# A change to a kernel

A Trainium2 kernel in Tile. Each change is traced through the code before it is run; then its result is given, and at the end why.

## The inputs

From the reference program:

~~~python
kernel_name = 'mk_prb_d2_jaxref_r8_4bf721'
~~~

The reference program's inputs, by name, type and shape:

~~~text
L0_attn_x: float32 [2, 1024, 512]
L0_attn_Wqkv: float32 [512, 384]
L0_attn_bqkv: float32 [384]
L0_attn_Wo: float32 [128, 512]
L0_attn_bo: float32 [512]
L0_ffn_W_res: float32 [16, 512]
L0_ffn_W_pre: float32 [4, 512]
L0_ffn_W_post: float32 [4, 512]
L0_ffn_H_res_base: float32 [4, 4]
L0_ffn_H_pre_base: float32 [4]
L0_ffn_H_post_base: float32 [4]
L0_ffn_gate: float32 [1]
L0_ffn_W_branch: float32 [128, 128]
L1_attn_Wq: float32 [4096, 512]
L1_attn_Wk_down: float32 [256, 512]
L1_attn_Wv_down: float32 [256, 512]
L1_attn_Wk_up: float32 [1024, 256]
L1_attn_Wv_up: float32 [1024, 256]
L1_attn_Wo: float32 [512, 4096]
L1_ffn_weight: float32 [512, 512]
L1_ffn_lora_A: float32 [8, 512, 16]
L1_ffn_lora_B: float32 [8, 16, 512]
L1_ffn_gw1: float32 [32, 512]
L1_ffn_gb1: float32 [32]
L1_ffn_ln_gamma: float32 [32]
L1_ffn_ln_beta: float32 [32]
L1_ffn_gw2: float32 [8, 32]
L1_ffn_gb2: float32 [8]
~~~

## The kernel

This version passes the check below.

~~~python
import math
from contextlib import ExitStack
import concourse.bass as bass
import concourse.tile as tile
from concourse import mybir
from concourse._compat import with_exitstack
F16 = mybir.dt.float16
F32 = mybir.dt.float32
AF = mybir.ActivationFunctionType
ALU = mybir.AluOpType
AX = mybir.AxisListType
PSUM = bass.MemoryType.PSUM
P = 128
S = 1024
NB = 2
NT = S // P
H = 512
NC = H // P
NH = 32
NG = 8
NEG = -1.0e30
CAPACITY = 768.0
LN_EPS = 1e-5
RMS_EPS = 1.1920929e-07
FB, HB, PB, LB = 6, 4, 3, 3
POOL_ROWS = ()
LP = (0, 1)
SK0, SKN, MX0, PH = 0, 128, 18, 16
PSCALE = 16384.0
@with_exitstack
def tile_model(ctx: ExitStack, tc: tile.TileContext, out: bass.AP, a: dict):
    nc = tc.nc
    V, A, G = nc.vector, nc.scalar, nc.gpsimd
    const = ctx.enter_context(tc.tile_pool(name="const", bufs=1))
    sb = ctx.enter_context(tc.tile_pool(name="sb", bufs=2))
    ps = ctx.enter_context(tc.tile_pool(name="ps", bufs=2, space=PSUM))
    count = [0]
    def T(tag, shape, dt=F32, bufs=None):
        count[0] += 1
        kw = {} if bufs is None else {"bufs": bufs}
        return sb.tile(shape, dt, tag=tag, name=f"{tag}_{count[0]}", **kw)
    def C(name, shape, dt=F32):
        return const.tile(shape, dt, tag=name, name=name)
    def PP(shape=(P, 512)):
        count[0] += 1
        return ps.tile(list(shape), F32, tag="pp", name=f"pp_{count[0]}", bufs=3)
    def bc(ap, axis, n):
        return ap.unsqueeze(axis).to_broadcast(
            [*ap.shape[:axis], n, *ap.shape[axis:]])
    PASSES = ((0, 0), (0, 1), (1, 0))
    def mm3(dst, pairs):
        n = len(pairs)
        for i, (lhs, rhs) in enumerate(pairs):
            for j, (l, r) in enumerate(PASSES):
                nc.tensor.matmul(dst, lhs(l), rhs(r),
                                 start=(i == 0 and j == 0),
                                 stop=(i == n - 1 and j == 2))
    def split_pool(stage, hl_hi, hl_lo, scale):
        G.tensor_scalar(stage, stage, scale, 1.0, ALU.mult, ALU.mult)
        G.tensor_scalar(hl_hi, stage, 1.0, 1.0, ALU.mult, ALU.mult)
        G.tensor_tensor(hl_lo, stage, hl_hi, ALU.subtract)
    def split_dve(src, hl_hi, hl_lo, scale):
        V.tensor_scalar(hl_hi, src, scale, None, ALU.mult)
        V.scalar_tensor_tensor(hl_lo, src, scale, hl_hi, ALU.mult, ALU.subtract)
    def evac(src, hl_hi, hl_lo, scale):
        A.activation(hl_hi, src, AF.Copy, scale=scale)
        return V.scalar_tensor_tensor(hl_lo, src, scale, hl_hi, ALU.mult, ALU.subtract)
    A.preload_act_table_set("natural_log_exp_and_others")
    mask = C("mask", [P, 512])
    G.memset(mask, 0.0)
    G.affine_select(mask[:, 384:512], mask[:, 384:512], [[-1, P]],
                    ALU.is_ge, NEG, base=0, channel_multiplier=1)
    ones = C("ones", [P, P], F16)
    G.memset(ones, 1.0)
    pm = C("pm", [P, 8])
    for e in range(8):
        G.memset(pm[:, e:e + 1], 8.0 - e)
    def bcast_rows(name, src, n):
        t = C(name, [P, n])
        nc.sync.dma_start(t, src.partition_broadcast(P))
        return t
    acc = {}
    def load_x(b):
        for t in range(NT):
            acc[b, t] = C(f"acc{b}_{t}", [P, H])
            nc.sync.dma_start(acc[b, t], a["x"][(b * NT + t) * P:(b * NT + t + 1) * P, :])
    load_x(0)
    w0 = T("cmp", [P, NC * 2 * S], F16, bufs=1)
    cut = [0]
    def part0(*shape):
        n = math.prod(shape)
        v = w0[:, cut[0]:cut[0] + n]
        cut[0] += n
        return v
    wqk0 = part0(NC, 2, 256).rearrange("p (c l n) -> p c l n", c=NC, l=2)
    wv0 = part0(NC, 2, 152).rearrange("p (c l n) -> p c l n", c=NC, l=2)
    wb0 = part0(2, P).rearrange("p (l n) -> p l n", l=2)
    wo0 = part0(2, H).rearrange("p (l n) -> p l n", l=2)
    st_v = T("P", [P, NC, 152], bufs=PB)
    nc.sync.dma_start(st_v[:, :, 0:128], a["Wqkv"][:, 256:384].rearrange("(c p) n -> p c n", p=P))
    nc.sync.dma_start(st_v[:, :, 128:152], a["Wcat"].rearrange("(c p) n -> p c n", p=P))
    base24 = bcast_rows("base24", a["base"], 24)
    st_qk = T("P", [P, NC, 256], bufs=PB)
    nc.sync.dma_start(st_qk, a["Wqkv"][:, 0:256].rearrange("(c p) n -> p c n", p=P))
    bqkv = C("bqkv", [P, 3])
    nc.sync.dma_start(bqkv, a["bqkv"].rearrange("(t p) -> p t", p=P))
    st_o = T("P", [P, 5 * P], bufs=PB)
    nc.sync.dma_start(st_o[:, 0:P], a["Wbranch"])
    nc.sync.dma_start(st_o[:, P:], a["Wo0"])
    bo_st = T("f2k", [1, H], bufs=FB)
    nc.sync.dma_start(bo_st, a["bo"].unsqueeze(0))
    gate = bcast_rows("gate", a["gate"], 1)
    load_x(1)
    gb1 = bcast_rows("gb1", a["gb1"], 32)
    gam = bcast_rows("gam", a["ln_gamma"], 32)
    bet = bcast_rows("bet", a["ln_beta"], 32)
    gb2 = bcast_rows("gb2", a["gb2"], 8)
    gw2 = bcast_rows("gw2", a["gw2"], 256)
    bo = C("bo", [1, 2, H], F16)
    row = C("row", [1, P], F16)
    G.memset(row, 32.0)
    gs = C("gs", [P, 2])
    def split_w0a():
        evac(st_v[:, :, 128:152], wv0[:, :, 0, 128:152], wv0[:, :, 1, 128:152], 256.0)
        evac(st_v[:, :, 0:128], wv0[:, :, 0, 0:128], wv0[:, :, 1, 0:128], 8.0)
    def split_w0b():
        evac(st_qk, wqk0[:, :, 0, :], wqk0[:, :, 1, :], 8.0)
        A.activation(bqkv, bqkv, AF.Copy, scale=32.0)
        split_pool(st_o[:, 0:P], wb0[:, 0], wb0[:, 1], 32.0)
        split_pool(st_o[:, P:], wo0[:, 0], wo0[:, 1], 32.0)
        split_pool(bo_st, bo[:, 0], bo[:, 1], 32.0)
        A.activation(gs[:, 1:2], gate, AF.Exp, scale=-1.0)
        V.tensor_scalar(gs[:, 0:1], gs[:, 1:2], 1.0, 4.0, ALU.add, ALU.mult)
        V.reciprocal(gs[:, 0:1], gs[:, 0:1])
        V.tensor_tensor(gs[:, 1:2], gs[:, 1:2], gs[:, 0:1], ALU.mult)
    last_pool, last_row = [None], [None]
    def rsqrt(y, ve, tag):
        t = T(tag, list(ve.shape), bufs=2)
        A.activation(t, ve, AF.Ln)
        A.activation(y, t, AF.Exp, scale=-0.5)
        V.tensor_tensor(t, y, y, ALU.mult)
        V.tensor_tensor(t, t, ve, ALU.mult)
        V.tensor_scalar(t, t, -0.5, 1.5, ALU.mult, ALU.add)
        V.tensor_tensor(y, y, t, ALU.mult)
    def layernorm(b, tag):
        mv = C(f"mv{tag}{b}", [P, NT, 2])
        rs = C(f"rs{tag}{b}", [P, 3, NT])
        return mv, rs
    def layernorm_tiles(b, mv, rs, ts):
        ve = T("ve", [P, NT], bufs=2)
        sl = slice(ts[0], ts[-1] + 1)
        for t in ts:
            st = T("bnst", [P, 6], bufs=2)
            V.bn_stats(st, acc[b, t])
            V.bn_aggr(mv[:, t, :], st)
        V.tensor_scalar(ve[:, sl], mv[:, sl, 1], LN_EPS, None, ALU.add)
        rsqrt(rs[:, 0, sl], ve[:, sl], "rs")
        V.tensor_scalar(rs[:, 2, sl], rs[:, 0, sl], 4.0, None, ALU.mult)
        V.scalar_tensor_tensor(rs[:, 1, sl], mv[:, sl, 0], -1.0, rs[:, 2, sl],
                               ALU.mult, ALU.mult)
    def normed_T(b, mv, rs, t, dst, pool):
        xn = T("f2k", [P, NC, P], bufs=FB)
        xf = xn.rearrange("p c d -> p (c d)")
        hl = T("h2k", [P, NC, 2, P], F16, bufs=HB)
        if pool:
            G.tensor_scalar(xf, acc[b, t], rs[:, 2, t:t + 1], rs[:, 1, t:t + 1], ALU.mult, ALU.add)
        else:
            V.tensor_scalar(xf, acc[b, t], rs[:, 2, t:t + 1], rs[:, 1, t:t + 1], ALU.mult, ALU.add)
        A.activation(hl[:, :, 0, :], xn, AF.Copy)
        eng = G if pool else V
        lo = eng.tensor_tensor(hl[:, :, 1, :], xn, hl[:, :, 0, :], ALU.subtract)
        if pool:
            last_pool[0] = lo
        nc.sync.dma_start_transpose(dst, hl.rearrange("p c l d -> p (c l d)"))
    def proj_T(w, xT, half):
        p = PP()
        sl = slice(4 * half, 4 * half + 4)
        mm3(p, [(lambda l, c=c: w(c, l), lambda r, c=c: xT[:, sl, 2 * c + r, :])
                for c in range(NC)])
        return p
    def rows_scores(Q, K, i, causal):
        W = P * (i + 1) if causal else S
        pieces = [(0, W)] if W <= 512 else [(0, W // 2), (W // 2, W // 2)]
        got = []
        for o, w in pieces:
            count[0] += 1
            pt = ps.tile([P, 512], F32, tag="s", name=f"s_{count[0]}", bufs=3)
            mm3(pt[:, :w], [(lambda l: Q[:, l, i * P:(i + 1) * P],
                             lambda r: K[:, r, o:o + w])])
            got.append((o, w, pt))
        return got
    def rows_exp(pieces, causal, scale):
        W = pieces[-1][0] + pieces[-1][1]
        Pm = T("P", [P, S], bufs=PB)
        nm = T("nm", [P, 2], bufs=4)
        last = None
        for k, (o, w, pt) in enumerate(pieces):
            first = 1.0e30 if last is None else last
            if causal and o + w == W:
                last_row[0] = V.tensor_tensor_reduce(Pm[:, o:o + w], pt[:, :w], mask[:, 512 - w:],
                                       -scale, first, ALU.add, ALU.min,
                                       nm[:, k:k + 1])
            else:
                last_row[0] = V.tensor_scalar(Pm[:, o:o + w], pt[:, :w], -scale, first,
                                ALU.mult, ALU.min, accum_out=nm[:, k:k + 1])
            last = nm[:, k:k + 1]
        r = T("r", [P, 2], bufs=4)
        A.activation(Pm[:, :W], Pm[:, :W], AF.Exp, bias=last, scale=-1.0,
                     accum_out=r[:, 0:1])
        return Pm, r, W
    def rows_hi(Pm, r, W, pool):
        V.reciprocal(r[:, 1:2], r[:, 0:1])
        V.tensor_scalar(r[:, 1:2], r[:, 1:2], PSCALE, None, ALU.mult)
        hl = T("Phl", [P, NT, 2, P], F16, bufs=LB)
        p3 = Pm[:, :W].rearrange("p (j k) -> p j k", k=P)
        if pool:
            A.activation(Pm[:, :W], Pm[:, :W], AF.Copy, scale=r[:, 1:2])
            A.activation(hl[:, :W // P, 0, :], p3, AF.Copy)
        else:
            A.activation(hl[:, :W // P, 0, :], p3, AF.Copy, scale=r[:, 1:2])
        return hl
    def rows_lo(Pm, r, W, pool, hl, dst):
        n = W // P
        p3 = Pm[:, :W].rearrange("p (j k) -> p j k", k=P)
        if pool:
            G.tensor_tensor(hl[:, :n, 1, :], p3, hl[:, :n, 0, :], ALU.subtract)
        else:
            V.scalar_tensor_tensor(hl[:, :n, 1, :], p3, r[:, 1:2], hl[:, :n, 0, :],
                                   ALU.mult, ALU.subtract)
        nc.sync.dma_start_transpose(dst[:, 0:2 * n, :],
                                    hl[:, :n].rearrange("p j l k -> p (j l k)"))
    pending = []
    def row_step(Q, K, i, causal, scale, dst, pool):
        if Q is not None:
            pieces = rows_scores(Q, K, i, causal)
        if pending:
            *what, d = pending.pop()
            old = (*what, rows_hi(*what), d)
        else:
            old = None
        if Q is not None:
            pending.append((*rows_exp(pieces, causal, scale), pool, dst()))
        if old:
            rows_lo(*old)
    def attn_out(Vh, PT, half, causal):
        count[0] += 1
        p = ps.tile([P, 4, P], F32, tag="av", name=f"av_{count[0]}", bufs=2)
        nj = 4 * half + 4 if causal else NT
        for j in range(nj):
            q0 = max(0, j - 4 * half) if causal else 0
            for k, (l, r) in enumerate(PASSES):
                nc.tensor.matmul(p[:, q0:, :], Vh(j, l), PT[:, q0:, 2 * j + r, :],
                                 start=(j == 0 and k == 0),
                                 stop=(j == nj - 1 and k == 2))
        return p
    SC0 = 1.0 / (math.sqrt(128.0) * 1024.0)
    logit, Hm = {}, {}
    def front0(b):
        mv, rs = layernorm(b, "a")
        xT = T("xT", [P, NT, 2 * NC, P], F16, bufs=1)
        layernorm_tiles(b, mv, rs, range(NT))
        if b == 0:
            split_w0a()
        for t in range(NT):
            normed_T(b, mv, rs, t, xT[:, t], b == 1 or t % 2 == 1)
        ms = T("rms", [P, NT], bufs=2)
        V.tensor_tensor(ms, rs[:, 0], rs[:, 0], ALU.mult)
        V.tensor_tensor(ms, ms, mv[:, :, 1], ALU.mult)
        V.tensor_scalar(ms, ms, RMS_EPS, None, ALU.add)
        rf = T("rf", [P, NT], bufs=2)
        rsqrt(rf, ms, "rs")
        V.tensor_scalar(rf, rf, 1.0 / 1024.0, None, ALU.mult)
        lg = C(f"lg{b}", [P, NT, 24])
        Vh = T("V", [P, NT, 2, P], F16, bufs=2)
        for t in range(NT):
            p = PP()
            mm3(p[:, :152], [(lambda l, c=c: xT[:, t, 2 * c + l, :],
                              lambda r, c=c: wv0[:, c, r, :]) for c in range(NC)])
            evac(p[:, 0:128], Vh[:, t, 0, :], Vh[:, t, 1, :], 1.0)
            V.scalar_tensor_tensor(lg[:, t, :], p[:, 128:152], rf[:, t:t + 1], base24,
                                   ALU.mult, ALU.add)
        logit[b] = lg
        hh = C(f"hh{b}", [P, NT, 2, 4])
        l4 = lg[:, :, 16:24].rearrange("p t (k n) -> p t k n", k=2)
        h4 = hh
        mx = T("hmx", [P, NT, 2], bufs=1)
        V.tensor_reduce(mx, l4, AX.X, ALU.max)
        V.tensor_tensor(h4, l4, bc(mx, 3, 4), ALU.subtract)
        A.activation(h4, h4, AF.Exp)
        V.tensor_reduce(mx, h4, AX.X, ALU.add)
        V.reciprocal(mx, mx)
        V.tensor_tensor(h4, h4, bc(mx, 3, 4), ALU.mult)
        V.tensor_scalar(hh[:, :, 1, :], hh[:, :, 1, :], 1.0 / 128.0, None, ALU.mult)
        if b == 0:
            split_w0b()
        Q = T("Q", [P, 2, S], F16, bufs=2)
        K = T("K", [P, 2, S], F16, bufs=2)
        for half in range(2):
            sl = slice(512 * half, 512 * half + 512)
            for k, dst in ((0, Q), (1, K)):
                p = proj_T(lambda c, l: wqk0[:, c, l, k * P:(k + 1) * P], xT, half)
                A.activation(dst[:, 0, sl], p, AF.Identity, bias=bqkv[:, k:k + 1])
                V.scalar_tensor_tensor(dst[:, 1, sl], p, bqkv[:, k:k + 1],
                                       dst[:, 0, sl], ALU.add, ALU.subtract)
        return Q, K, Vh, xT, hh, rs
    def branch0(b, xT, hh):
        y4s = []
        for t in range(NT):
            p = PP((P, 4, P))
            for n in range(4):
                mm3(p[:, n], [(lambda l: xT[:, t, 2 * n + l, :], lambda r: wb0[:, r, :])])
            y4 = T("AO", [P, 4, P], bufs=8)
            for n in range(4):
                A.activation(y4[:, n], p[:, n], AF.Copy, scale=hh[:, t, 0, n:n + 1])
            y4s.append(y4)
        return y4s
    def branch0_add(b, t, y4, hh):
        G.tensor_tensor(y4[:, 0:2], y4[:, 0:2], y4[:, 2:4], ALU.add)
        y = T("y", [P, P], bufs=2)
        G.tensor_tensor(y, y4[:, 0], y4[:, 1], ALU.add)
        G.tensor_tensor(y4, bc(y, 1, 4), bc(hh[:, t, 1, :], 2, P), ALU.mult)
        af = acc[b, t]
        G.tensor_tensor(af, af, y4.rearrange("p i c -> p (i c)"), ALU.add)
    def attn0(b, Q, K, Vh):
        for half in range(2):
            PT = T("PTb", [P, 4, 2 * NT, P], F16, bufs=1)
            for i in range(4 * half, 4 * half + 4):
                row_step(Q, K, i, False, SC0, lambda: PT[:, i % 4], i % 2 in LP)
            row_step(None, None, None, None, None, None, None)
            p = attn_out(lambda j, l: Vh[:, j, l, :], PT, half, False)
            p = p.rearrange("p a b -> p (a b)")
            ao = T("f2k", [P, 512], bufs=FB)
            bv = bqkv[:, 2:3]
            V.tensor_scalar(ao, p, 1.0 / PSCALE, bv, ALU.mult, ALU.add)
            hl = T("wo", [P, 2, 512], F16, bufs=4)
            split_dve(ao, hl[:, 0], hl[:, 1], 1.0)
            for q in range(4):
                t = 4 * half + q
                p = PP()
                for r in range(2):
                    nc.tensor.matmul(p, row, bo[:, r], start=(r == 0), stop=False)
                for k, (l, r) in enumerate(PASSES):
                    nc.tensor.matmul(p, hl[:, l, q * P:(q + 1) * P], wo0[:, r, :],
                                     start=False, stop=(k == 2))
                V.scalar_tensor_tensor(acc[b, t], p, 1.0 / 1024.0, acc[b, t],
                                       ALU.mult, ALU.add)
    def sinkhorn(b, lg):
        Z = T("Z", [P, NT, 4, 4], bufs=1)
        Kt = T("Kt", [P, NT, 4, 4], bufs=1)
        M = T("M", [P, NT, 4, 4], bufs=1)
        aa = T("aa", [P, NT, 4], bufs=1)
        bb = T("bb", [P, NT, 4], bufs=1)
        f2 = lambda x: x.rearrange("p t i j -> p (t i) j")
        f1 = lambda x: x.rearrange("p t i -> p (t i)")
        cols = lambda x: x.rearrange("p t i j -> p t j i")
        def over_i(x):
            return bc(x, 2, 4)
        def over_j(x):
            return bc(f1(x), 2, 4)
        V.tensor_scalar(Z.rearrange("p t i j -> p t (i j)"), lg[:, :, 0:16], 10.0, None, ALU.mult)
        yield
        V.tensor_reduce(aa, Z, AX.X, ALU.max)
        V.tensor_tensor(f2(Z), f2(Z), over_j(aa), ALU.subtract)
        A.activation(M, Z, AF.Exp)
        V.tensor_reduce(aa, M, AX.X, ALU.add)
        A.activation(aa, aa, AF.Ln)
        V.tensor_tensor(f2(Z), f2(Z), over_j(aa), ALU.subtract)
        V.tensor_reduce(bb, cols(Z), AX.X, ALU.max)
        V.tensor_tensor(Z, Z, over_i(bb), ALU.subtract)
        A.activation(M, Z, AF.Exp)
        V.tensor_reduce(bb, cols(M), AX.X, ALU.add)
        A.activation(bb, bb, AF.Ln)
        V.tensor_tensor(Z, Z, over_i(bb), ALU.subtract)
        A.activation(Kt, Z, AF.Exp)
        yield
        fresh = True
        for it in range(1, 50):
            if fresh:
                V.tensor_reduce(aa, Kt, AX.X, ALU.add)
            else:
                V.tensor_tensor(M, Kt, over_i(bb), ALU.mult)
                V.tensor_reduce(aa, M, AX.X, ALU.add)
            fresh = False
            V.reciprocal(aa, aa)
            V.tensor_tensor(f2(M), f2(Kt), over_j(aa), ALU.mult)
            V.tensor_reduce(bb, cols(M), AX.X, ALU.add)
            V.reciprocal(bb, bb)
            if it == 25:
                A.activation(aa, aa, AF.Ln)
                A.activation(bb, bb, AF.Ln)
                V.tensor_tensor(f2(Z), f2(Z), over_j(aa), ALU.add)
                V.tensor_tensor(Z, Z, over_i(bb), ALU.add)
                A.activation(Kt, Z, AF.Exp)
                fresh = True
            yield
        V.tensor_tensor(M, M, over_i(bb), ALU.mult)
        Hm[b] = C(f"Hm{b}", [P, NT, 4, 4])
        V.tensor_scalar(Hm[b], M, gs[:, 0:1], None, ALU.mult)
        for n in range(4):
            V.tensor_scalar(Hm[b][:, :, n, n], Hm[b][:, :, n, n], gs[:, 1:2], None, ALU.add)
    def mix0(b, t, rs, pool):
        xr = T("f2k", [P, H], bufs=FB)
        nc.sync.dma_start(xr, a["x"][(b * NT + t) * P:(b * NT + t + 1) * P, :])
        G.tensor_scalar(xr, xr, rs[:, 2, t:t + 1], rs[:, 1, t:t + 1], ALU.mult, ALU.add)
        for j in range(NC):
            xj = xr[:, j * P:(j + 1) * P]
            if pool:
                m = T("f2k", [P, H], bufs=FB)
                for i in range(NC):
                    A.activation(m[:, i * P:(i + 1) * P], xj, AF.Copy, scale=Hm[b][:, t, i, j:j + 1])
                G.tensor_tensor(acc[b, t], acc[b, t], m, ALU.add)
                continue
            for i in range(NC):
                d = acc[b, t][:, i * P:(i + 1) * P]
                V.scalar_tensor_tensor(d, xj, Hm[b][:, t, i, j:j + 1], d, ALU.mult, ALU.add)
    SC1 = 1.0 / (math.sqrt(128.0) * 128.0)
    xT1, cmp, last_lat = {}, {}, [None]
    def lat_weights():
        wl = T("PTa", [P, 4, 2, NC, P], F16, bufs=1)
        for mc in range(4):
            st = T("f2k", [P, NC, P], bufs=FB)
            nc.gpsimd.dma_start(st, a["Wlat"][mc])
            split_pool(st, wl[:, mc, 0], wl[:, mc, 1], 32.0)
        return wl
    def lat_block(b, wl, th):
        p = proj_T(lambda c, l: wl[:, l, c, :], xT1[b], th)
        return p
    def lat_evac(b, mc, th, p):
        cm = cmp[b]
        for hh in range(2):
            h = 2 * mc + hh
            for par in range(2):
                src = p[hh * 64:hh * 64 + 64, :].rearrange("p (m a e) -> p e a m", a=4, e=2)[:, par]
                dst = cm[par * 64:par * 64 + 64, :, :, h * P + 64 * th:h * P + 64 * th + 64]
                last_lat[0] = evac(src, dst[:, :, 0, :], dst[:, :, 1, :], 0.125)
    def latents(b, wl=None):
        cmp[b] = T("cmp", [P, NC, 2, S], F16, bufs=1)
        if wl is not None:
            for th in range(2):
                for mc in range(4):
                    lat_evac(b, mc, th, lat_block(b, wl[:, mc], th))
            return
        for mc in range(4):
            st = T("f2k", [P, NC, P], bufs=FB)
            nc.gpsimd.dma_start(st, a["Wlat"][mc])
            w1 = T("wq", [P, 2, NC, P], F16, bufs=2)
            split_pool(st, w1[:, 0], w1[:, 1], 32.0)
            for th in range(2):
                lat_evac(b, mc, th, lat_block(b, w1, th))
    def load_w(tag, src, scale, bufs):
        st = T("f2k", [P, 512], bufs=FB)
        nc.gpsimd.dma_start(st, src)
        hl = T(tag, [P, 2, 512], F16, bufs=bufs)
        split_pool(st, hl[:, 0], hl[:, 1], scale)
        return hl
    def kv(b, g):
        w = load_w("h2k", a["Wup"][g], 32.0, HB).rearrange("p l (s c d) -> p l s c d", s=2, c=2)
        cm = cmp[b]
        K = T("K", [P, 2, S], F16, bufs=2)
        for half in range(2):
            sl = slice(512 * half, 512 * half + 512)
            p = PP()
            mm3(p, [(lambda l, c=c: w[:, l, 0, c, :],
                     lambda r, c=c: cm[:, c, r, sl]) for c in range(2)])
            evac(p, K[:, 0, sl], K[:, 1, sl], 1.0 / 64.0)
        Vh = T("V", [P, 2, NT, P], F16, bufs=2)
        for half in range(2):
            p = PP((P, 4, P))
            for q in range(4):
                t = 4 * half + q
                mm3(p[:, q], [(lambda l, c=c: cm[:, 2 + c, l, t * P:(t + 1) * P],
                               lambda r, c=c: w[:, r, 1, c, :]) for c in range(2)])
            sl = slice(4 * half, 4 * half + 4)
            evac(p, Vh[:, 0, sl], Vh[:, 1, sl], 1.0 / 64.0)
        return K, Vh
    def qproj_w(b, h):
        return load_w("wq", a["Wq"][h], 32.0, 2).rearrange("p l (c d) -> p l c d", c=NC)
    def qproj(b, w, Q, half):
        p = proj_T(lambda c, l: w[:, l, c, :], xT1[b], half)
        sl = slice(512 * half, 512 * half + 512)
        evac(p, Q[:, 0, sl], Q[:, 1, sl], 0.125)
    def wo_block(b, t, AOs, wos, last):
        p = PP()
        q0 = (t % 4) * P
        mm3(p, [(lambda l, q=q: AOs[q][:, l, q0:q0 + P],
                 lambda r, q=q: wos[q][:, r, :]) for q in range(4)])
        V.scalar_tensor_tensor(acc[b, t], p, 1.0 / 256.0, acc[b, t], ALU.mult, ALU.add)
        if last:
            nc.scalar.dma_start(out[(b * NT + t) * P:(b * NT + t + 1) * P, :], acc[b, t])
    def head_av(Vh, PT, half):
        p = attn_out(lambda j, l: Vh[:, l, j, :], PT, half, True)
        ao = T("AO", [P, 2, 512], F16, bufs=8)
        evac(p.rearrange("p a b -> p (a b)"), ao[:, 0], ao[:, 1], 1.0 / PSCALE)
        return ao
    def layer1_attn(extra):
        N = NB * NH
        fill = {}
        def at(h, s, f):
            h, s = h + s // NT, s % NT
            fill.setdefault((h, s), []).append(f)
        kvs, Qs, PTs, AOs, wos, qw = {}, {}, {}, {}, {}, {}
        def load_q(h):
            qw[h] = qproj_w(h // NH, h % NH)
        def q_half(h, half):
            if half == 0:
                Qs[h] = T("Q", [P, 2, S], F16, bufs=2)
            qproj(h // NH, qw[h], Qs[h], half)
        def av(h, half):
            AOs[h, half] = head_av(kvs[h // 4][1], PTs[h, half], half)
        def load_wo(h):
            n = h % NH
            wos[h] = load_w("wo", a["WoT"][n * P:(n + 1) * P, :], 32.0, 4)
        def wo(g, t):
            hs = range(4 * g, 4 * g + 4)
            wo_block(g // NG, t, [AOs[h, t // 4] for h in hs], [wos[h] for h in hs],
                     g % NG == NG - 1)
        def kv_next(g):
            kvs[g] = kv(g // NG, g % NG)
        kv_next(0)
        load_q(0)
        q_half(0, 0)
        q_half(0, 1)
        load_q(1)
        for h in range(N):
            new = (h + 1) % NH == 0
            if h + 2 < N:
                at(h, 6, lambda h=h: load_q(h + 2))
            if h + 1 < N:
                at(h, 6 if new else 1, lambda h=h: q_half(h + 1, 0))
                at(h, 7 if new else 4, lambda h=h: q_half(h + 1, 1))
            at(h, 7, lambda h=h: av(h, 0))
            at(h, 12, lambda h=h: av(h, 1))
            if h % 4 == 2 and h + 2 < N:
                at(h, 12 if h % NH == NH - 2 else 3, lambda h=h: kv_next(h // 4 + 1))
            if h % 4 == 3:
                g = h // 4
                for t in range(4):
                    at(h, 8 + t, lambda g=g, t=t: wo(g, t))
                for t in range(4):
                    at(h, 13 + t, lambda g=g, t=t: wo(g, 4 + t))
                for q in range(4):
                    at(h, 4 - q, lambda q=q, g=g: load_wo(4 * g + q))
        for k, fs in extra.items():
            fill[k] = fs + fill.get(k, [])
        for h in range(N + 2):
            for s in range(NT):
                if h < N:
                    if s == 0:
                        PTs[h, 0] = T("PTa", [P, 4, NT, P], F16, bufs=1)
                    if s == 4:
                        PTs[h, 1] = T("PTb", [P, 4, 2 * NT, P], F16, bufs=1)
                    row_step(Qs[h], kvs[h // 4][0], s, True, SC1,
                             lambda: PTs[h, s // 4][:, s % 4], s in POOL_ROWS and h < PH)
                elif pending:
                    row_step(None, None, None, None, None, None, None)
                for f in fill.pop((h, s), []):
                    f()
        assert not fill
    ohs, wts = {}, {}
    def gating_w():
        st = T("f2k", [P, NC, 32], bufs=FB)
        nc.gpsimd.dma_start(st, a["gw1T"])
        hl = C("gw1", [P, NC, 2, 32], F16)
        split_dve(st, hl[:, :, 0, :], hl[:, :, 1, :], 32.0)
        return hl
    def gating(b, gw1, xts):
        p = PP((P, NT, 32))
        for t in range(NT):
            xt = xts(t)
            mm3(p[:, t], [(lambda l, c=c: xt[:, 2 * c + l, :],
                           lambda r, c=c: gw1[:, c, r, :]) for c in range(NC)])
        h = T("f2k", [P, NT, 32], bufs=FB)
        sq = T("f2k", [P, NT, 32], bufs=FB)
        m = T("gm", [P, NT], bufs=1)
        rs = T("grs", [P, NT], bufs=1)
        V.scalar_tensor_tensor(h, p, 1.0 / 128.0, bc(gb1, 1, NT), ALU.mult, ALU.add)
        V.tensor_reduce(m, h, AX.X, ALU.add)
        V.tensor_scalar(m, m, 1.0 / 32.0, None, ALU.mult)
        V.tensor_tensor(h, h, bc(m, 2, 32), ALU.subtract)
        V.tensor_tensor(sq, h, h, ALU.mult)
        V.tensor_reduce(m, sq, AX.X, ALU.add)
        V.tensor_scalar(m, m, 1.0 / 32.0, LN_EPS, ALU.mult, ALU.add)
        rsqrt(rs, m, "rs")
        V.tensor_tensor(h, h, bc(rs, 2, 32), ALU.mult)
        V.tensor_tensor(h, h, bc(gam, 1, NT), ALU.mult)
        V.tensor_tensor(h, h, bc(bet, 1, NT), ALU.add)
        V.tensor_scalar(h, h, 0.0, None, ALU.max)
        gt = T("gt", [P, NT, 8], bufs=1)
        for e in range(8):
            V.tensor_tensor(sq, h, bc(gw2[:, e * 32:(e + 1) * 32], 1, NT), ALU.mult)
            V.tensor_reduce(gt[:, :, e], sq, AX.X, ALU.add)
        V.tensor_tensor(gt, gt, bc(gb2, 1, NT), ALU.add)
        oh = C(f"oh{b}", [P, NT, 2, 8])
        tv = T("tv", [P, 2, NT], bufs=1)
        eq = T("eq", [P, NT, 8], bufs=1)
        for k in range(2):
            V.tensor_reduce(tv[:, k], gt, AX.X, ALU.max)
            V.tensor_tensor(eq, gt, bc(tv[:, k], 2, 8), ALU.is_equal)
            V.tensor_tensor(eq, eq, bc(pm, 1, NT), ALU.mult)
            V.tensor_reduce(m, eq, AX.X, ALU.max)
            V.tensor_tensor(oh[:, :, k, :], eq, bc(m, 2, 8), ALU.is_equal)
            if k == 0:
                V.scalar_tensor_tensor(gt, oh[:, :, 0, :], NEG, gt, ALU.mult, ALU.add)
        tg = C(f"tg{b}", [P, 2, NT])
        V.tensor_tensor(tg[:, 1], tv[:, 1], tv[:, 0], ALU.subtract)
        A.activation(tg[:, 1], tg[:, 1], AF.Exp)
        V.tensor_scalar(m, tg[:, 1], 1.0, None, ALU.add)
        V.reciprocal(tg[:, 0], m)
        V.tensor_tensor(tg[:, 1], tg[:, 1], tg[:, 0], ALU.mult)
        cs = T("cs", [P, 16], bufs=2)
        V.tensor_reduce(cs, oh.rearrange("p t k e -> p (k e) t"), AX.X, ALU.add)
        ch = C(f"ch{b}", [P, 16], F16)
        V.tensor_copy(ch, cs)
        ohs[b] = (oh, tg, ch)
    def weights_of():
        p = PP()
        for b in range(NB):
            nc.tensor.matmul(p[:, :16], ones, ohs[b][2], start=(b == 0), stop=(b == NB - 1))
        al = C("al", [P, 16])
        V.tensor_scalar(al, p[:, :16], CAPACITY, None, ALU.is_le)
        for b in range(NB):
            oh, tg, _ = ohs[b]
            w = C(f"wt{b}", [P, NT, 8])
            u = T("wtu", [P, NT, 8], bufs=1)
            for k, d in ((0, w), (1, u)):
                V.tensor_tensor(d, oh[:, :, k, :], bc(tg[:, k], 2, 8), ALU.mult)
                V.tensor_tensor(d, d, bc(al[:, 8 * k:8 * k + 8], 1, NT), ALU.mult)
            V.tensor_tensor(w, w, u, ALU.add)
            wts[b] = w
    ffw = {}
    def ffn_w():
        w = T("cmp", [P, 6, 2, H], F16, bufs=1)
        parts = [(a["WmT"][c * P:(c + 1) * P, :], 64.0) for c in range(NC)]
        parts += [(a["loraA"], 4.0), (a["loraB"], 16.0)]
        for k, (src, scale) in enumerate(parts):
            st = T("f2k", [P, H], bufs=FB)
            nc.gpsimd.dma_start(st, src)
            split_pool(st, w[:, k, 0], w[:, k, 1], scale)
            ffw["ABCDEF"[k]] = w[:, k]
    def ffn_block(b, t):
        xT = xT1[b]
        pa = PP()
        la = ffw["E"].rearrange("p l (c d) -> p l c d", c=NC)
        mm3(pa[:, :P], [(lambda l, c=c: xT[:, t, 2 * c + l, :],
                         lambda r, c=c: la[:, r, c, :]) for c in range(NC)])
        tw = T("tw", [P, 8, 16], bufs=2)
        V.scalar_tensor_tensor(tw, pa[:, :P].rearrange("p (e r) -> p e r", r=16), 1.0 / 16.0,
                               bc(wts[b][:, t, :], 2, 16), ALU.mult, ALU.mult)
        hl = T("twhl", [P, 2, P], F16, bufs=2)
        split_dve(tw.rearrange("p e r -> p (e r)"), hl[:, 0], hl[:, 1], 1.0)
        tT = T("twT", [P, 2, P], F16, bufs=2)
        nc.sync.dma_start_transpose(tT, hl.rearrange("p l d -> p (l d)"))
        p = PP()
        mm3(p, [(lambda l, c=c: xT[:, t, 2 * c + l, :],
                 lambda r, c=c: ffw["ABCD"[c]][:, r, :]) for c in range(NC)]
            + [(lambda l: tT[:, l, :], lambda r: ffw["F"][:, r, :])])
        V.scalar_tensor_tensor(acc[b, t], p, 1.0 / 256.0, acc[b, t], ALU.mult, ALU.add)
    f0, ln1 = {}, {}
    f0[0] = front0(0)
    with tc.high_priority():
        for _ in sinkhorn(0, logit[0]):
            pass
    wl = lat_weights()
    attn0(0, *f0[0][:3])
    y4s = branch0(0, *f0[0][3:5])
    for t in range(NT):
        branch0_add(0, t, y4s[t], f0[0][4])
    f0[1] = front0(1)
    y4s = branch0(1, *f0[1][3:5])
    attn0(1, *f0[1][:3])
    def new_xT(b):
        xT1[b] = T("xT", [P, NT, 2 * NC, P], F16, bufs=1)
    def xT_tile(b, t, pool):
        normed_T(b, *ln1[b], t, xT1[b][:, t], pool)
    def tile_of(b, t):
        d = T("h2k", [P, 2 * NC, P], F16, bufs=HB)
        normed_T(b, *ln1[b], t, d, True)
        return d
    new_xT(0)
    ln1[0] = layernorm(0, "b")
    for k in range(2):
        ts = range(4 * k, 4 * k + 4)
        for t in ts:
            mix0(0, t, f0[0][5], t % 2 == 1)
        layernorm_tiles(0, *ln1[0], ts)
        for t in ts:
            xT_tile(0, t, t % 2 == 1)
    latents(0, wl)
    with tc.issue_after(last_pool[0].ins):
        for t in range(NT):
            branch0_add(1, t, y4s[t], f0[1][4])
    gw1 = gating_w()
    chain = sinkhorn(1, logit[1])
    with tc.issue_after(last_lat[0].ins):
        next(chain)
    def late_norm():
        ln1[1] = layernorm(1, "b")
        layernorm_tiles(1, *ln1[1], range(NT))
    extra = {}
    def put(h, s, f):
        extra.setdefault((h + s // NT, s % NT), []).append(f)
    def chain_step():
        with tc.issue_after(last_row[0].ins):
            next(chain, None)
    for k in range(51):
        put(0, SK0 + k * SKN // 51, chain_step)
    for t in range(NT):
        put(MX0, 4 * t, lambda t=t: mix0(1, t, f0[1][5], True))
    put(MX0 + 4, 1, late_norm)
    put(2, 0, lambda: gating(0, gw1, lambda t: xT1[0][:, t]))
    put(MX0 + 6, 0, lambda: gating(1, gw1, lambda t: tile_of(1, t)))
    put(MX0 + 8, 0, weights_of)
    put(30, 4, lambda: new_xT(1))
    for t in range(NT):
        put(30, 4 + t // 2, lambda t=t: xT_tile(1, t, t % 2 == 1))
    put(31, 1, lambda: latents(1))
    for b in range(NB):
        put(32 * b + 28, 0, ffn_w)
        for t in range(NT):
            put(32 * b + 29, t, lambda b=b, t=t: ffn_block(b, t))
    layer1_attn(extra)
def kernel(**inputs):
    import numpy as np
    import concourse.bacc as bacc
    from concourse.bass_utils import run_bass_kernel_spmd
    g = {k: np.asarray(v) for k, v in inputs.items()}
    c = np.ascontiguousarray
    kd = g["L1_attn_Wk_down"].reshape(NG, 32, H)
    vd = g["L1_attn_Wv_down"].reshape(NG, 32, H)
    lat = np.concatenate([kd, vd], axis=1).reshape(4, P, NC, P)
    up = np.stack([g["L1_attn_Wk_up"].reshape(NG, P, 2, P),
                   g["L1_attn_Wv_up"].reshape(NG, P, 2, P)])
    arrays = {
        "x": g["L0_attn_x"].reshape(NB * S, H),
        "Wqkv": g["L0_attn_Wqkv"],
        "bqkv": g["L0_attn_bqkv"],
        "Wo0": g["L0_attn_Wo"],
        "bo": g["L0_attn_bo"],
        "Wcat": np.concatenate([g["L0_ffn_W_res"], g["L0_ffn_W_pre"], g["L0_ffn_W_post"]]).T,
        "base": np.concatenate([g["L0_ffn_H_res_base"].reshape(-1), g["L0_ffn_H_pre_base"],
                                g["L0_ffn_H_post_base"]]),
        "gate": g["L0_ffn_gate"],
        "Wbranch": g["L0_ffn_W_branch"],
        "Wq": g["L1_attn_Wq"].reshape(NH, P, NC, P).transpose(0, 3, 2, 1).reshape(NH, P, H),
        "Wlat": lat.transpose(0, 3, 2, 1),
        "Wup": up.transpose(1, 4, 0, 3, 2).reshape(NG, P, H),
        "WoT": g["L1_attn_Wo"].T,
        "WmT": g["L1_ffn_weight"].T,
        "loraA": g["L1_ffn_lora_A"].transpose(1, 0, 2).reshape(NC, P, P).transpose(1, 0, 2).reshape(P, H),
        "loraB": g["L1_ffn_lora_B"].reshape(P, H),
        "gw1T": g["L1_ffn_gw1"].reshape(32, NC, P).transpose(2, 1, 0),
        "gb1": g["L1_ffn_gb1"],
        "ln_gamma": g["L1_ffn_ln_gamma"],
        "ln_beta": g["L1_ffn_ln_beta"],
        "gw2": g["L1_ffn_gw2"].reshape(-1),
        "gb2": g["L1_ffn_gb2"],
    }
    nc = bacc.Bacc("TRN2", target_bir_lowering=False, num_devices=1)
    feed, aps = {}, {}
    for name, v in arrays.items():
        feed[f"in_{name}"] = c(v)
        aps[name] = nc.dram_tensor(f"in_{name}", feed[f"in_{name}"].shape, F32,
                                   kind="ExternalInput").ap()
    out = nc.dram_tensor("out_0", (NB * S, H), F32, kind="ExternalOutput").ap()
    with tile.TileContext(nc, schedule_with_timeline_sim=True) as tc:
        tile_model(tc, out, aps)
    r = run_bass_kernel_spmd(nc, [feed], core_ids=[0])
    return r.results[0]["out_0"].reshape(NB, S, H)
~~~

## The check

Each version is built for the chip and then run in the instruction-level simulator with its race detector on. The run must end, and the outputs must be finite and agree with the reference within bounds. A version can fail by a data race, a semaphore race, a deadlock, NaN or inf, wrong values, a read of memory that it has not written, or a refusal by the build. The simulator fills memory that was never written with NaN and refuses most reads of bytes that still belong to an earlier tile. Tile gives a tile its slot at its first write; tiles of one tag take their slots in the order in which the code first writes them, while other ready work may be reordered; a deadlock over slots is found when the kernel is built. The race detector takes semaphore waits and drains, with what follows from them, as order. Queue order serves between TensorE's matmuls and transposes, except in the row-tile case below; on another engine it does not order a compute instruction's write after an earlier compute instruction's read, whatever the distance. It also counts as data races, when nothing orders them, two engines on one PSUM bank and 32-partition quadrant, reads included; two matmuls from different row tiles of one tiling mode into one bank and quadrant; and two Pool instructions in which different Q7 cores both read or both write the same 16 partitions, the cores being counted from each operand's start partition. A wait on an engine's compute instruction covers its earlier compute instructions. Most reads of SBUF or PSUM bytes last written under another tensor's name are refused, padding included.

## Change 1, to the kernel above

~~~diff
--- before.py
+++ after.py
@@ -22,8 +22,10 @@
 CAPACITY = 768.0
 LN_EPS = 1e-5
 RMS_EPS = 1.1920929e-07
-FB, HB, PB, LB = 6, 4, 3, 3
+FB, HB, PB, LB, XB = 4, 4, 3, 3, 4
+DK = 0
 POOL_ROWS = ()
+ACT_ACC = (0, 0)
 LP = (0, 1)
 SK0, SKN, MX0, PH = 0, 128, 18, 16
 PSCALE = 16384.0
@@ -133,7 +135,7 @@
         V.tensor_scalar(gs[:, 0:1], gs[:, 1:2], 1.0, 4.0, ALU.add, ALU.mult)
         V.reciprocal(gs[:, 0:1], gs[:, 0:1])
         V.tensor_tensor(gs[:, 1:2], gs[:, 1:2], gs[:, 0:1], ALU.mult)
-    last_pool, last_row = [None], [None]
+    last_pool, last_row, last_mix = [None], [None], [None]
     def rsqrt(y, ve, tag):
         t = T(tag, list(ve.shape), bufs=2)
         A.activation(t, ve, AF.Ln)
@@ -321,29 +323,35 @@
         G.tensor_tensor(y4, bc(y, 1, 4), bc(hh[:, t, 1, :], 2, P), ALU.mult)
         af = acc[b, t]
         G.tensor_tensor(af, af, y4.rearrange("p i c -> p (i c)"), ALU.add)
-    def attn0(b, Q, K, Vh):
-        for half in range(2):
-            PT = T("PTb", [P, 4, 2 * NT, P], F16, bufs=1)
-            for i in range(4 * half, 4 * half + 4):
-                row_step(Q, K, i, False, SC0, lambda: PT[:, i % 4], i % 2 in LP)
-            row_step(None, None, None, None, None, None, None)
-            p = attn_out(lambda j, l: Vh[:, j, l, :], PT, half, False)
-            p = p.rearrange("p a b -> p (a b)")
-            ao = T("f2k", [P, 512], bufs=FB)
-            bv = bqkv[:, 2:3]
-            V.tensor_scalar(ao, p, 1.0 / PSCALE, bv, ALU.mult, ALU.add)
-            hl = T("wo", [P, 2, 512], F16, bufs=4)
-            split_dve(ao, hl[:, 0], hl[:, 1], 1.0)
-            for q in range(4):
-                t = 4 * half + q
-                p = PP()
-                for r in range(2):
-                    nc.tensor.matmul(p, row, bo[:, r], start=(r == 0), stop=False)
-                for k, (l, r) in enumerate(PASSES):
-                    nc.tensor.matmul(p, hl[:, l, q * P:(q + 1) * P], wo0[:, r, :],
-                                     start=False, stop=(k == 2))
-                V.scalar_tensor_tensor(acc[b, t], p, 1.0 / 1024.0, acc[b, t],
-                                       ALU.mult, ALU.add)
+    def attn0_rows(half, Q, K):
+        PT = T("PTb", [P, 4, 2 * NT, P], F16, bufs=1)
+        for i in range(4 * half, 4 * half + 4):
+            row_step(Q, K, i, False, SC0, lambda: PT[:, i % 4], i % 2 in LP)
+        row_step(None, None, None, None, None, None, None)
+        return PT
+    def attn0_out(b, half, Vh, PT):
+        p = attn_out(lambda j, l: Vh[:, j, l, :], PT, half, False)
+        p = p.rearrange("p a b -> p (a b)")
+        ao = T("f2k", [P, 512], bufs=FB)
+        bv = bqkv[:, 2:3]
+        A.activation(ao, p, AF.Identity, bias=bv, scale=1.0 / PSCALE)
+        hl = T("wo", [P, 2, 512], F16, bufs=4)
+        A.activation(hl[:, 0], ao, AF.Copy)
+        G.tensor_tensor(hl[:, 1], ao, hl[:, 0], ALU.subtract)
+        for q in range(4):
+            t = 4 * half + q
+            p = PP()
+            for r in range(2):
+                nc.tensor.matmul(p, row, bo[:, r], start=(r == 0), stop=False)
+            for k, (l, r) in enumerate(PASSES):
+                nc.tensor.matmul(p, hl[:, l, q * P:(q + 1) * P], wo0[:, r, :],
+                                 start=False, stop=(k == 2))
+            if ACT_ACC[b]:
+                m = T("f2k", [P, 512], bufs=FB)
+                A.activation(m, p, AF.Copy, scale=1.0 / 1024.0)
+                G.tensor_tensor(acc[b, t], acc[b, t], m, ALU.add)
+            else:
+                V.scalar_tensor_tensor(acc[b, t], p, 1.0 / 1024.0, acc[b, t], ALU.mult, ALU.add)
     def sinkhorn(b, lg):
         Z = T("Z", [P, NT, 4, 4], bufs=1)
         Kt = T("Kt", [P, NT, 4, 4], bufs=1)
@@ -373,25 +381,34 @@
         V.tensor_tensor(Z, Z, over_i(bb), ALU.subtract)
         A.activation(Kt, Z, AF.Exp)
         yield
-        fresh = True
+        def sums(d, x, rows):
+            if b == 0:
+                V.tensor_reduce(d, x if rows else cols(x), AX.X, ALU.add)
+            elif rows:
+                G.tensor_tensor(h2, x[:, :, :, 0:2], x[:, :, :, 2:4], ALU.add)
+                G.tensor_tensor(d, h2[:, :, :, 0], h2[:, :, :, 1], ALU.add)
+            else:
+                h3 = h2.rearrange("p t i j -> p t (i j)").rearrange("p t (k j) -> p t k j", k=2)
+                G.tensor_tensor(h3, x[:, :, 0:2, :], x[:, :, 2:4, :], ALU.add)
+                G.tensor_tensor(d, h3[:, :, 0, :], h3[:, :, 1, :], ALU.add)
+            V.reciprocal(d, d)
+        E = V if b == 0 else G
+        h2 = T("h2", [P, NT, 4, 2], bufs=1)
+        x = Kt
         for it in range(1, 50):
-            if fresh:
-                V.tensor_reduce(aa, Kt, AX.X, ALU.add)
-            else:
-                V.tensor_tensor(M, Kt, over_i(bb), ALU.mult)
-                V.tensor_reduce(aa, M, AX.X, ALU.add)
-            fresh = False
-            V.reciprocal(aa, aa)
-            V.tensor_tensor(f2(M), f2(Kt), over_j(aa), ALU.mult)
-            V.tensor_reduce(bb, cols(M), AX.X, ALU.add)
-            V.reciprocal(bb, bb)
+            if x is not Kt:
+                E.tensor_tensor(M, Kt, over_i(bb), ALU.mult)
+            sums(aa, x, True)
+            x = M
+            E.tensor_tensor(f2(M), f2(Kt), over_j(aa), ALU.mult)
+            sums(bb, M, False)
             if it == 25:
                 A.activation(aa, aa, AF.Ln)
                 A.activation(bb, bb, AF.Ln)
                 V.tensor_tensor(f2(Z), f2(Z), over_j(aa), ALU.add)
                 V.tensor_tensor(Z, Z, over_i(bb), ALU.add)
                 A.activation(Kt, Z, AF.Exp)
-                fresh = True
+                x = Kt
             yield
         V.tensor_tensor(M, M, over_i(bb), ALU.mult)
         Hm[b] = C(f"Hm{b}", [P, NT, 4, 4])
@@ -399,7 +416,7 @@
         for n in range(4):
             V.tensor_scalar(Hm[b][:, :, n, n], Hm[b][:, :, n, n], gs[:, 1:2], None, ALU.add)
     def mix0(b, t, rs, pool):
-        xr = T("f2k", [P, H], bufs=FB)
+        xr = T("xr", [P, H], bufs=XB)
         nc.sync.dma_start(xr, a["x"][(b * NT + t) * P:(b * NT + t + 1) * P, :])
         G.tensor_scalar(xr, xr, rs[:, 2, t:t + 1], rs[:, 1, t:t + 1], ALU.mult, ALU.add)
         for j in range(NC):
@@ -412,7 +429,7 @@
                 continue
             for i in range(NC):
                 d = acc[b, t][:, i * P:(i + 1) * P]
-                V.scalar_tensor_tensor(d, xj, Hm[b][:, t, i, j:j + 1], d, ALU.mult, ALU.add)
+                last_mix[0] = V.scalar_tensor_tensor(d, xj, Hm[b][:, t, i, j:j + 1], d, ALU.mult, ALU.add)
     SC1 = 1.0 / (math.sqrt(128.0) * 128.0)
     xT1, cmp, last_lat = {}, {}, [None]
     def lat_weights():
@@ -661,13 +678,15 @@
         for _ in sinkhorn(0, logit[0]):
             pass
     wl = lat_weights()
-    attn0(0, *f0[0][:3])
+    for half in range(2):
+        attn0_out(0, half, f0[0][2], attn0_rows(half, *f0[0][:2]))
     y4s = branch0(0, *f0[0][3:5])
     for t in range(NT):
         branch0_add(0, t, y4s[t], f0[0][4])
     f0[1] = front0(1)
     y4s = branch0(1, *f0[1][3:5])
-    attn0(1, *f0[1][:3])
+    attn0_out(1, 0, f0[1][2], attn0_rows(0, *f0[1][:2]))
+    PT01 = attn0_rows(1, *f0[1][:2])
     def new_xT(b):
         xT1[b] = T("xT", [P, NT, 2 * NC, P], F16, bufs=1)
     def xT_tile(b, t, pool):
@@ -682,6 +701,9 @@
         ts = range(4 * k, 4 * k + 4)
         for t in ts:
             mix0(0, t, f0[0][5], t % 2 == 1)
+        if k == DK:
+            with tc.issue_after(last_mix[0].ins):
+                attn0_out(1, 1, f0[1][2], PT01)
         layernorm_tiles(0, *ln1[0], ts)
         for t in ts:
             xT_tile(0, t, t % 2 == 1)
~~~

### Trace

1. Hunks in order.
- Constants: `FB` 6 to 4, new `XB = 4`, `DK = 0`, `ACT_ACC = (0, 0)`.
- `last_mix` cell added.
- `attn0` becomes `attn0_rows` (tags P, Phl, PTb, PSUM s) and `attn0_out` (av, f2k, wo, pp, `acc`). `ao` and its split move from VectorE to ScalarE and GpSimd.
- `sinkhorn`: helper `sums`, engine `E`, tile `h2`, `x` in place of `fresh`.
- `mix0`: the x tile moves to tag `xr`; the VectorE op is recorded.
- Calls: batch 1's second `attn0_out` moves into the loop over `k`, under `issue_after(last_mix[0].ins)`.

2. Space, since a tag of four 2 KiB tiles is new. Const pool, bytes per partition: acc 32768; mask, bo 4096; ones, row 512; pm, bqkv, gate, gs 128; base24 96; gb1, gam, bet, gb2, gw2 1440; mv 256, rs 384; lg 1536, hh 512, Hm 1024; gw1 512, oh 1024, tg 128, ch 64, al 64, wt 512. Sum 45056.
The sb pool: cmp, xT, AO, PTb at 16384 each make 65536. P and Phl at 12288 each make 24576. f2k, h2k, V, Q, K, PTa, wo, xr at 8192 each make 65536. wq 4096. Z, Kt, M, aa, bb 1792; h2 256; y 1024; nm, r 256; ve, rs, bnst, rms, rf, hmx 384; gating small tiles and wtu 1024; tw, twhl, twT 3072. Sum 167552.
Total 212608. The Trainium skill's SBUF page gives 224 KiB active less 16 KiB of scratch, that is about 208 KiB. It fits by only about 200 bytes. Any small hidden reservation of the builder is not printed, so this margin is the thinnest point.

3. Does `FB = 4` starve f2k? Longest simultaneous holdings: `bo_st` held from its DMA until `split_pool(bo_st, ...)`. That split needs only its DMA and const `bo`, not an `xn`, so it cannot wait on the `xn` tiles behind it. `gating` holds `h` and `sq`, two slots; the `xn` tiles of `tile_of` come earlier and each ends at its subtract. `ffn_w` stages may wait for tag cmp. At (28, 0) the last `kv` reader of the old cmp was written at (26, 3), with its own stage earlier in f2k order. Each holder's release needs only things written earlier.

4. `mix0` pool trips: t=1 writes four `m` tiles, t=3 four more. Each goes when `G.tensor_tensor(acc[b, t], acc[b, t], m, ALU.add)` has read it. The source `xr` now sits in its own four slots, so an x tile no longer competes with its own `m` tiles. Trips t=0..3 fill the four xr slots; t=4 waits until one is free, and t=0's reads need `Hm[0]` and `acc[0, 0]`, both earlier. No cycle.

5. Operands of `attn0_out`. `A.activation(ao, p, AF.Identity, bias=bv, scale=1.0 / PSCALE)` computes scale*in+bias, equal to the old mult/add. It reads fp32 PSUM and writes SBUF. `A.activation(hl[:, 0], ao, AF.Copy)` and `G.tensor_tensor(hl[:, 1], ao, hl[:, 0], ALU.subtract)` touch SBUF only, so GpSimd's ban on PSUM is respected. hl[:, 0] is the fp16 rounding and hl[:, 1] the remainder. `ACT_ACC[b]` is 0 for both b, leaving the VectorE accumulation.

6. Does deferring `attn0_out(1, 1, f0[1][2], PT01)` lose its inputs? PT01 holds PTb's single slot; the next PTb writer is head 0's rows 4 to 7 in layer 1, later. V has two slots; the next tile after batch 1's is in `kv(0)`, later. `wo0` lies in `w0`, tag cmp, one slot; the next cmp tile comes from `latents(0, wl)`, after the whole loop. `k == DK` is true on trip k=0, so the reads precede that tile. `bo`, `row`, `bqkv` are const. `pending` was drained by the last `row_step(None, ...)` in `attn0_rows`, so no row is left behind.

7. Is `last_mix[0]` set at its use? For k=0, t=0 and t=2 pass pool False, so it holds the final VectorE op of t=2. The edge reaches only VectorE instructions traced in the block: the four accumulations for t=4..7. Could t=2's mix wait on them? It needs xr, `Hm[0]`, rs and `acc[0, 2]`; none comes from `acc[1, 4..7]`. The PE may fill three pp slots and stall on the fourth until VectorE reaches those reads, but mix0 uses no PSUM. `ao` follows the m tiles of t=1 and t=3 in f2k, and those need nothing from attn0_out. No deadlock.

8. `acc[1, 4..7]` now receives its addend later. Batch 1's first `bn_stats` was in `front0(1)`, before; `branch0_add(1, ...)` and `mix0(1, ...)` only add, and `late_norm` is written after all of them. Input x for the mix is reread from DRAM. Values agree up to rounding.

9. Sinkhorn, by iteration. it=1: `x` is Kt, so `sums(aa, Kt, True)`, reciprocal, `M = Kt*aa`, `sums(bb, M, False)`. it=2: `x` is M, so M = Kt*bb, then aa. it=25 sets `x = Kt` after Z and Kt are rebuilt, so it=26 starts fresh. it=49 ends with M = Kt*aa and bb, and the final product follows. This matches `fresh`. The yields stay at 1+1+49 = 51: one next, then 51 steps, the last running the tail that writes `Hm[1]`.

10. For b=1, rows: h2[t,i,j] = x[t,i,j]+x[t,i,j+2], then d = h2[...,0]+h2[...,1], four columns summed. Columns: h2's eight values per t are viewed as k=2 by j=4; h3[t,k,j] = x[t,k,j]+x[t,k+2,j], and d[t,j] adds k=0 and 1, four rows summed. h2 is fully written (8 values per t) before each read.
The inputs are fp32 in SBUF, `over_i(bb)` broadcasts by a zero step within the partition, and no operand moves partitions. Every operand starts at partition 0, so each Q7 core stays on its own 16 partitions. Hand-offs to `V.reciprocal` and back, and h2's reuse as two views, are tile accesses that Tile tracks.

11. Does `chain_step`'s `issue_after(last_row[0].ins)` mis-hold the GpSimd ops? The anchor is a VectorE instruction, so only VectorE ops get the edge; GpSimd ops keep their data dependencies. An anchor is always traced before the step. For b=0, `h2` is created but never written or read; slots are given at first write, so it takes none and no NaN can come from it.

12. Forecast: no race, stale read or cyclic wait was found. The riskiest new access is the late read of `wo0` out of the single cmp slot, closed by `latents(0, wl)` standing after the loop whose k=0 trip holds `attn0_out`. What remains is the thin space margin and the unprinted handling of an unused tile. A pass is expected.

Verdict before the run: it passes the check (chance of passing: 80 in 100).

### Result

The version passed the check.

## Why change 1 passed

A near version deadlocked:

~~~text
DeadlockException: Deadlock detected!
Tile cmp_266_2004 (needed by I-2018, InstActivation from kernel.py::66) is waiting for a slot of tag 'cmp' of pool 'sb' (bufs=1); all of that tag's slots are held by cmp_1_97.
Tile pp_270_2068 (needed by I-2069, InstMatmult from kernel.py::55) is waiting for a slot of tag 'pp' of pool 'ps' (bufs=3); all of that tag's slots are held by pp_267_2005, pp_268_2026, pp_269_2047.
Tile wq_412_2811 (needed by I-2813, InstTensorScalarPtr from kernel.py::60) is waiting for a slot of tag 'wq' of pool 'sb' (bufs=2); all of that tag's slots are held by wq_362_2592, wq_367_2629.
[cut]
~~~

From that version to this one (the hunks that bear on the fault; 4 others are left out):

~~~diff
--- before.py
+++ after.py
@@ -23,6 +23,8 @@
 LN_EPS = 1e-5
 RMS_EPS = 1.1920929e-07
-FB, HB, PB, LB = 6, 4, 3, 3
+FB, HB, PB, LB, XB = 4, 4, 3, 3, 4
+DK = 0
 POOL_ROWS = ()
+ACT_ACC = (0, 0)
 LP = (0, 1)
 SK0, SKN, MX0, PH = 0, 128, 18, 16
@@ -322,27 +324,33 @@
         af = acc[b, t]
         G.tensor_tensor(af, af, y4.rearrange("p i c -> p (i c)"), ALU.add)
-    def attn0(b, Q, K, Vh):
-        for half in range(2):
-            PT = T("PTb", [P, 4, 2 * NT, P], F16, bufs=1)
-            for i in range(4 * half, 4 * half + 4):
-                row_step(Q, K, i, False, SC0, lambda: PT[:, i % 4], i % 2 in LP)
-            row_step(None, None, None, None, None, None, None)
-            p = attn_out(lambda j, l: Vh[:, j, l, :], PT, half, False)
-            p = p.rearrange("p a b -> p (a b)")
-            ao = T("f2k", [P, 512], bufs=FB)
-            bv = bqkv[:, 2:3]
-            V.tensor_scalar(ao, p, 1.0 / PSCALE, bv, ALU.mult, ALU.add)
-            hl = T("wo", [P, 2, 512], F16, bufs=4)
-            split_dve(ao, hl[:, 0], hl[:, 1], 1.0)
-            for q in range(4):
-                t = 4 * half + q
-                p = PP()
-                for r in range(2):
-                    nc.tensor.matmul(p, row, bo[:, r], start=(r == 0), stop=False)
-                for k, (l, r) in enumerate(PASSES):
-                    nc.tensor.matmul(p, hl[:, l, q * P:(q + 1) * P], wo0[:, r, :],
-                                     start=False, stop=(k == 2))
-                V.scalar_tensor_tensor(acc[b, t], p, 1.0 / 1024.0, acc[b, t],
-                                       ALU.mult, ALU.add)
+    def attn0_rows(half, Q, K):
+        PT = T("PTb", [P, 4, 2 * NT, P], F16, bufs=1)
+        for i in range(4 * half, 4 * half + 4):
+            row_step(Q, K, i, False, SC0, lambda: PT[:, i % 4], i % 2 in LP)
+        row_step(None, None, None, None, None, None, None)
+        return PT
+    def attn0_out(b, half, Vh, PT):
+        p = attn_out(lambda j, l: Vh[:, j, l, :], PT, half, False)
+        p = p.rearrange("p a b -> p (a b)")
+        ao = T("f2k", [P, 512], bufs=FB)
+        bv = bqkv[:, 2:3]
+        A.activation(ao, p, AF.Identity, bias=bv, scale=1.0 / PSCALE)
+        hl = T("wo", [P, 2, 512], F16, bufs=4)
+        A.activation(hl[:, 0], ao, AF.Copy)
+        G.tensor_tensor(hl[:, 1], ao, hl[:, 0], ALU.subtract)
+        for q in range(4):
+            t = 4 * half + q
+            p = PP()
+            for r in range(2):
+                nc.tensor.matmul(p, row, bo[:, r], start=(r == 0), stop=False)
+            for k, (l, r) in enumerate(PASSES):
+                nc.tensor.matmul(p, hl[:, l, q * P:(q + 1) * P], wo0[:, r, :],
+                                 start=False, stop=(k == 2))
+            if ACT_ACC[b]:
+                m = T("f2k", [P, 512], bufs=FB)
+                A.activation(m, p, AF.Copy, scale=1.0 / 1024.0)
+                G.tensor_tensor(acc[b, t], acc[b, t], m, ALU.add)
+            else:
+                V.scalar_tensor_tensor(acc[b, t], p, 1.0 / 1024.0, acc[b, t], ALU.mult, ALU.add)
     def sinkhorn(b, lg):
         Z = T("Z", [P, NT, 4, 4], bufs=1)
@@ -677,4 +686,6 @@
     f0[1] = front0(1)
     y4s = branch0(1, *f0[1][3:5])
+    attn0_out(1, 0, f0[1][2], attn0_rows(0, *f0[1][:2]))
+    PT01 = attn0_rows(1, *f0[1][:2])
     def new_xT(b):
         xT1[b] = T("xT", [P, NT, 2 * NC, P], F16, bufs=1)
@@ -691,9 +702,11 @@
         for t in ts:
             mix0(0, t, f0[0][5], t % 2 == 1)
+        if k == DK:
+            with tc.issue_after(last_mix[0].ins):
+                attn0_out(1, 1, f0[1][2], PT01)
         layernorm_tiles(0, *ln1[0], ts)
         for t in ts:
             xT_tile(0, t, t % 2 == 1)
     latents(0, wl)
-    attn0(1, *f0[1][:3])
     with tc.issue_after(last_pool[0].ins):
         for t in range(NT):
~~~

The easiest place to break was batch 1's deferred second half. `attn0_out(1, 1, f0[1][2], PT01)` reads `wo0`, a view of `w0`, and `w0` holds the only slot of tag cmp. The next cmp tile is made in `latents(0, wl)`. The call stands under `if k == DK:` with `DK = 0`, inside the loop before `latents(0, wl)`, so the last reads of `w0` are written before the new tile needs its slot.

The near version had `attn0(1, *f0[1][:3])` after `latents(0, wl)`. Its message shows cmp_266_2004 waiting for a slot held by cmp_1_97, which is `w0`, the first tile that `T` makes. Three pp tiles, pp_267_2005 to pp_269_2047, are held and pp_270_2068 waits; the numbering makes them the `lat_block` outputs, whose `evac` writes into cmp_266. The late `wo0` matmuls write pp tiles too, and these come after pp_270 in the tag. Thus cmp waits for the `wo0` reads, those wait for pp, and pp waits for cmp. The wq line is likely downstream.

The deciding rule comes from the check's text: tiles of one tag are first written in code order. The message confirms the holders.

The `issue_after(last_mix[0].ins)` edge closes no second cycle: it points at trip t=2's VectorE mix, which needs nothing from that call.

On a chip. No chip run of this version is shown, and a pass in the simulator leaves that open.

The trace in hindsight. Step 6 decided it: "`wo0` lies in `w0`, tag cmp, one slot", with the next cmp tile written after the loop. The near version's deadlock is the failure that this step ruled out. Step 7 rightly closed the other possible cycle, through the added edge and the three pp slots.

Recounted, the pools come to 45056 and 167552 bytes, 212608 together, about 200 below the limit of about 212,800; the yields come to 51, taken by one `next` and 51 steps, the last of which runs the tail.

The pass settles both open doubts of step 12 for the build: the thin margin fits, and batch 0's unwritten `h2` does no harm. Those two rested on unprinted builder behaviour.

To carry over. When work is moved later past other tile writes, list every view it still reads, including slices cut from a tile whose tag has one slot, and check that its last read is written before the next tile of that tag, or at least waits for nothing that in turn waits for that tile.
